# A change to a kernel

A Trainium2 kernel in raw Bass. Each change is traced through the code before it is run; then its result is given, and at the end why.

## The inputs

From the reference program:

~~~python
kernel_name = 'mk_metaformer_d4_conv_nhwc768_r4_ae4983'
~~~

The reference program's inputs, by name, type and shape:

~~~text
x: float32 [4, 16, 16, 192]
L0_conv_qkv_w: float32 [144, 48]
L0_conv_proj_w: float32 [192, 192]
L0_conv_proj_b: float32 [192]
L0_ffn_Wg: float32 [3, 192]
L0_ffn_W1: float32 [3, 192, 768]
L0_ffn_b1: float32 [3, 768]
L0_ffn_W2: float32 [3, 768, 192]
L0_ffn_b2: float32 [3, 192]
L1_conv_w1: complex64 [4, 48, 48]
L1_conv_b1: complex64 [4, 48]
L1_conv_w2: complex64 [4, 48, 48]
L1_conv_b2: complex64 [4, 48]
L1_conv_Wb: float32 [192, 192]
L1_conv_bb: float32 [192]
L1_ffn_w_router: float32 [192, 8]
L1_ffn_wi: float32 [8, 192, 768]
L1_ffn_wo: float32 [8, 768, 192]
L2_conv_w_qkv: float32 [576, 192]
L2_conv_b_qkv: float32 [576]
L2_conv_lora_A: float32 [12, 192]
L2_conv_lora_B: float32 [576, 12]
L2_conv_w_proj: float32 [192, 192]
L2_conv_b_proj: float32 [192]
L2_conv_rel_pos_h: float32 [31, 16]
L2_conv_rel_pos_w: float32 [31, 16]
L2_ffn_Wg: float32 [192, 8]
L2_ffn_W1: float32 [8, 192, 768]
L2_ffn_b1: float32 [8, 768]
L2_ffn_W2: float32 [8, 768, 192]
L2_ffn_b2: float32 [8, 192]
L3_conv_qkv_w: float32 [192, 576]
L3_conv_qkv_b: float32 [576]
L3_conv_FacTu_w: float32 [192, 16]
L3_conv_q_facts_w: float32 [16, 16]
L3_conv_v_facts_w: float32 [16, 16]
L3_conv_FacTv_w: float32 [16, 192]
L3_conv_rel_pos_h: float32 [95, 16]
L3_conv_rel_pos_w: float32 [95, 16]
L3_conv_proj_w: float32 [192, 192]
L3_conv_proj_b: float32 [192]
L3_ffn_Wg: float32 [3, 192]
L3_ffn_W1: float32 [3, 192, 768]
L3_ffn_b1: float32 [3, 768]
L3_ffn_W2: float32 [3, 768, 192]
L3_ffn_b2: float32 [3, 192]
~~~

## The kernel

This version passes the check below. Parts that the changes do not touch are left out, as marked.

~~~python
import itertools
from contextlib import ExitStack
import numpy as np
import concourse.bass as bass
from concourse import mybir
F32 = mybir.dt.float32
F32R = mybir.dt.float32r
I32 = mybir.dt.int32
U32 = mybir.dt.uint32
ALU = mybir.AluOpType
ACT = mybir.ActivationFunctionType
AX_X = mybir.AxisListType.X
P = 128
D = 192
D2 = D - 128
HC = 96
IMGS = 4
SIDE = 16
IMG_TOK = SIDE * SIDE
TOK = IMGS * IMG_TOK
TILES = TOK // P
HEADS = 12
HD = 16
# ... lines 24 to 28 left out
HALF_HEADS = HEADS // 2
PIECES = (0, 4), (4, 6), (6, 10), (10, 12)
# ... lines 31 to 35 left out
E_TOP1, E_MOE = 3, 8
DMA = 16
START = 1
CHUNKS = 3
# ... lines 40 to 42 left out
BEFORE = 2
# ... lines 44 to 48 left out
PAIRS_OF_TILES = TILES // 2
# ... lines 50 to 53 left out
        self.eng, self.sem, self.count, self.base = eng, sem, 0, None
    def step(self, ins):
        self.count += 1
        ins.then_inc(self.sem, 1)
        self.eng.wait_ge(self.sem, self.count if self.base is None else self.base + self.count)
    def enter(self, i, per):
        self.before, self.per, self.count, self.base = self.count, per, 0, i * per + self.count
# ... lines 61 to 63 left out
class Net:
    def __init__(self, nc, ctx, dram):
        self.nc, self.ctx, self.dram, self.sems = nc, ctx, dram, []
        sb = self.sb
# ... lines 68 to 70 left out
        self.x_chan = self.x_wide[0:HC, :, :]
# ... lines 72 to 87 left out
        self.b2 = sb("b2", [P, 2, D])
        self.area = sb("area", [P, 2 * FCH * TOK])
        self.hidden = self.area[:, :].rearrange("p (b f t) -> p b f t", b=2, f=FCH)
        self.psum = ctx.enter_context(nc.psum_tensor("psum", [P, 8, 512], F32))
# ... lines 92 to 103 left out
        self.q_dram = nc.dram_tensor("q_scratch", [2, 2, 3, HC, IMGS, IMG_TOK], F32, kind="Internal").ap()
        self.k_dram = nc.dram_tensor("k_scratch", [2, 2, HC, IMGS, IMG_TOK], F32, kind="Internal").ap()
# ... lines 106 to 108 left out
        self.experts = Experts(self)
# ... lines 110 to 112 left out
    def sb(self, name, shape, dt=F32):
        return self.ctx.enter_context(self.nc.sbuf_tensor(name, shape, dt))
    def sem(self, name):
        self.sems.append(self.nc.alloc_semaphore(name))
        return self.sems[-1]
# ... lines 118 to 134 left out
        self.net, self.l2, self.l3 = net, l2, l3
        d, sb = net.dram, net.sb
        self.first_loaded = net.sem("prep_first_loaded")
        self.loaded_second = net.sem("prep_second_loaded")
        self.loaded = net.sem("prep_loaded")
# ... lines 140 to 142 left out
        self.added = net.sem("prep_lowrank_added")
# ... lines 144 to 172 left out
        ps = self.net.psum
# ... lines 174 to 187 left out
        ps, done = self.net.psum, self.lowrank_ps
# ... lines 189 to 228 left out
class Norm:
    BANKS = (0, 1), (4, 5), (3, 6), (0, 1)
    def __init__(self, net, n, gate=None, split=False):
        tag = f"ln{n}"
        self.net, self.which, self.gate, self.split = net, n % 2, gate, split
        if split:
            self.tokens_high = net.sem(tag + "_tokens_high")
        self.x_chan_ready = net.sem(tag + "_x_chan_ready")
# ... lines 237 to 245 left out
        net = self.net
# ... lines 247 to 252 left out
        net = self.net
# ... lines 254 to 260 left out
    def vector(self, dve, loaded=None):
# ... lines 262 to 270 left out
        net = self.net
# ... lines 272 to 281 left out
        net = self.net
# ... lines 283 to 287 left out
    def route(self, pe, q):
        net, gate = self.net, self.gate
        if q == 0:
            pe.wait_ge(gate.loaded, DMA * len(gate.loads))
        pe.wait_ge(self.x_chan_ready, 2 * q + 2)
# ... lines 293 to 301 left out
        net = self.net
# ... lines 303 to 305 left out
    def take_turned(self, act, q, banks):
        net = self.net
        for half in range(2):
            act.wait_ge(self.turned, 2 * q + half + 1)
            act.copy(net.x_chan[:, half, IMG_TOK * q:IMG_TOK * (q + 1)],
                     net.psum[0:HC, banks[half], 0:IMG_TOK]).then_inc(self.x_chan_ready, 1)
# ... lines 312 to 320 left out
    def split_high(self, act, q):
        net, tiles = self.net, slice(2 * q, 2 * q + 2)
        act.wait_ge(self.normed, q + 1)
        act.copy(net.experts.high[:, tiles, :], net.x_norm[:, tiles, 0:D]).then_inc(self.tokens_high, 1)
    def split_low(self, dve, q):
        net, tiles = self.net, slice(2 * q, 2 * q + 2)
# ... lines 327 to 329 left out
def layer_norm(net, norm, first=None, start=()):
    with net.nc.Block() as block:
        @block.sync
        def _(sp):
            for loads, sem in start:
                start_loads(net, sp, loads, sem)
            if first is not None:
                loads, sem = first
                sp.wait_ge(sem, DMA * len(loads))
# ... lines 339 to 347 left out
def start_loads(net, queue, loads, loaded):
    with net.nc.allow_non_contiguous_dma(reason="a few bias rows"):
        for dst, src in loads:
            queue.dma_start(dst, src).then_inc(loaded, DMA)
# ... lines 352 to 364 left out
        after = 2 * SIDE * HC + 8 * TOK
# ... lines 366 to 377 left out
def attention(net, m, prep=None):
    nc, ps, tag = net.nc, net.psum, m.tag
    sem = net.sem
# ... lines 381 to 386 left out
    loaded = [sem(f"{tag}_heads_loaded{n}") for n in range(len(PIECES))]
# ... lines 388 to 414 left out
    def store(eng, kind, half, part, first, last, done):
        dst = net.k_dram[part, half] if kind == KEY else net.q_dram[part, half, kind]
        src = (parts.high, parts.low)[part][kind][half]
        src = src.bitcast(F32) if part == 0 else src
        eng.dma_start(dst[:, first:last, :], src.rearrange("p (i t) -> p i t", i=IMGS)[:, first:last, :]).then_inc(done, DMA)
    def load_queries(eng, i, piece):
        half, (first, last) = piece // 2, PIECES[piece]
        for at, part, of in ((0, 0, kinds), (K0, 1, kinds), (QROWS, 0, 1)):
            src = net.q_dram[part, half, 0:of, :, i, :].rearrange("k (c n) t -> (k c) n t", n=HALF_HEADS)
            eng.dma_start(q_parts[at:at + HD * of, first:last, :].bitcast(F32),
                          src[:, first - HALF_HEADS * half:last - HALF_HEADS * half, :]).then_inc(loaded[piece], DMA)
    def load_keys(eng, i, piece):
        half, (first, last) = piece // 2, PIECES[piece]
        for at, part in ((0, 0), (K0, 0), (QROWS, 1)):
            src = net.k_dram[part, half, :, i, :].rearrange("(c n) t -> c n t", n=HALF_HEADS)
            eng.dma_start(k_parts[at:at + HD, first:last, :].bitcast(F32),
                          src[:, first - HALF_HEADS * half:last - HALF_HEADS * half, :]).then_inc(loaded[piece], DMA)
# ... lines 432 to 478 left out
    def project_scalar(act):
        for b in range(4):
            half, tc = b // 2, b % 2
            act.wait_ge(qk_ps, b + 1)
            dst, src = parts.query[:, half, 512 * tc:512 * (tc + 1)], ps[0:HC, b, :]
            if m.local:
                dst = dst.rearrange("p (i c t) -> p i c t", i=2, c=2)
                src = src.rearrange("p (i t c) -> p i c t", i=2, c=2)
            act.activation(dst, src, ACT.Identity, bias=m.bq[:, 0, half:half + 1]).then_inc(q_sb, 1)
# ... lines 488 to 507 left out
    def project_vector(dve):
        def keys(b):
            half, tc = b % 2, b // 2
            dve.wait_ge(qk_ps, 4 + b + 1)
            dve.tensor_scalar(parts.keys[:, half, 512 * tc:512 * (tc + 1)], ps[0:HC, 4 + b, :],
                              m.bq[:, 1, half:half + 1], 0.25, ALU.add, ALU.mult).then_inc(k_sb, 1)
        def values(first):
            for b in (first, first + 1):
                dve.wait_ge(v_ps, b + 1)
                dve.tensor_tensor(net.v_tok[:, 2 * b:2 * b + 2, :],
                                  ps[:, 2 + b, 0:2 * D].rearrange("p (t c) -> p t c", t=2),
                                  m.bv[:, :, :].to_broadcast([P, 2, D]), ALU.add).then_inc(v_sb, 1)
# ... lines 520 to 549 left out
    def all_steps(eng, step, peeled=1):
# ... lines 551 to 563 left out
    def store_heads(eng, i, g, done):
        eng.wait_ge(mixed_sb, i * GROUPS + (g + 1))
        src = tiles_of(net.mixed, i).rearrange("p t c -> p (t c)")[
            :, 2 * HD * GH * g:2 * HD * GH * (g + 1)].rearrange("p (n x) -> p n x", n=GH)
        dst = net.o_dram[bass.ds(i, 1), group(g), :, :].rearrange("i n (p t) c -> p (i n) (t c)", t=2)
        eng.dma_start(dst, src).then_inc(done, DMA)
# ... lines 570 to 576 left out
    with nc.Block() as block:
# ... lines 578 to 626 left out
        def _(pe):
# ... lines 628 to 630 left out
            def look(i, s):
                n = i * PAIRS + s
                for piece, (first, _) in enumerate(PIECES):
                    if first == 2 * s:
                        pe.wait_ge(loaded[piece], i * per_load + per_load)
# ... lines 636 to 658 left out
            def step(i, s):
                peeled = isinstance(i, int)
                if peeled and s == 0:
                    pe.wait_ge(const_loaded, consts)
                look(i, s)
                if peeled and s == behind:
                    pe.wait_ge(k_sb, 4)
                    pe.wait_ge(v_sb, 4)
                scores = not peeled or s >= behind
                if scores and behind == 2:
                    score(i * PAIRS + (s - behind), (s - behind) % PAIRS)
                if not peeled or s >= 4:
                    j, g = quad_at(i, s, 2)
                    if s % 2 == 0:
                        mix_quad(j, g)
                    else:
                        turn(j * GROUPS + g)
                if scores and behind == 1:
                    score(i * PAIRS + (s - behind), (s - behind) % PAIRS)
# ... lines 678 to 710 left out
            def step(i, s):
                early = isinstance(i, int)
                if m.local and s % 2 == 1:
                    g = s // 2
                    act.wait_ge(clipped, i * GROUPS + (g + 1))
                    act.activation(m.pad_exp[:, group(g), :], m.pad_arg[:, group(g), :], ACT.Exp).then_inc(pad_exp, 1)
                scores = not early or s >= behind
                if scores and behind == 2:
                    exponential(i * PAIRS + (s - 2), (s - 2) % PAIRS, i * GROUPS + (s - 3) // 2)
                if s % 2 == 0 and (not early or s >= 4):
                    j, g = quad_at(i, s, 2)
                    take_mix(j * GROUPS + g)
                if scores and behind == 1:
                    exponential(i * PAIRS + (s - 1), (s - 1) % PAIRS, i * GROUPS + (s - 2) // 2)
# ... lines 725 to 733 left out
        def _(dve):
# ... lines 735 to 754 left out
            def finish(i, g):
# ... lines 756 to 758 left out
                src = heads[:, :, :, HD].rearrange("p c n -> p n c")
                if m.local:
# ... lines 761 to 764 left out
                    src = sums
# ... lines 766 to 775 left out
            def step(i, s):
                maximum(i, s)
                if behind == 2 and s % 2 == 0 and not isinstance(i, int):
                    finish(i - 1, s // 2)
                if behind == 1 and s % 2 == 1 and (s == 5 or not isinstance(i, int)):
                    finish(*quad_at(i, s, 2))
# ... lines 782 to 792 left out
        def _(pool):
# ... lines 794 to 810 left out
            def step(i, s):
                shift(i, s)
                if isinstance(i, int):
                    store_rest(i + 2, s)
                if isinstance(i, int) and i == 0:
                    return
                if s in (1, 3):
                    stage_v(i, s // 2)
                if m.local and s % 2 == 1:
                    if s == 1:
                        need(pool, stored, (i - 1) * (DMA * GROUPS))
                    store_heads(pool, i - 1, s // 2, stored)
            nc.gpsimd.tensor_tensor(net.x_res[:, :, :], net.x_res[:, :, :],
                                    m.pb[:, :, :].to_broadcast([P, TILES, D]), ALU.add)
            for a, b in ((HD, QROWS), (K0 + HD, P)):
                pool.dma_start(k_parts[a:b, :, :].bitcast(F32), net.onehot_dram[a:b, :].rearrange(
                    "r (u t) -> r u t", u=1).to_broadcast([b - a, HEADS, IMG_TOK])).then_inc(const_loaded, DMA)
            for g in range(GROUPS if m.local else 0):
                pool.dma_start(q_parts[HD:QROWS, group(g), :].bitcast(F32),
                               net.near_dram[:, g:g + 1, :].to_broadcast([2 * SIDE, GH, IMG_TOK])).then_inc(const_loaded, DMA)
# ... lines 831 to 837 left out
                pass
def tile_of(i, k):
    return bass.ds(2 * i + k, 1)
def tiles_of(buf, i):
    return buf[:, bass.ds(2 * i, 2), :]
# ... lines 843 to 849 stand in the diff
    out_ps = net.sem(tag + "_out_psum")
    out_banks = (4, 5, 6, 2)
    with nc.Block() as block:
        @block.sync
        def _(sp):
            for loads, loaded in start:
                start_loads(net, sp, loads, loaded)
# ... lines 857 to 888 left out
        def _(act):
            for b in range(4):
                act.wait_ge(turned, b + 1)
                act.copy(net.x_chan[:, b % 2, 512 * (b // 2):512 * (b // 2 + 1)], ps[0:HC, b, :]).then_inc(turned_sb, 1)
            norm.scalar(act)
        @block.vector
        def _(dve):
            for b in range(4):
                dve.wait_ge(out_ps, b + 1)
                res = net.x_res[:, 2 * b:2 * b + 2, :]
                dve.tensor_tensor(res, ps[:, out_banks[b], 0:2 * D].rearrange("p (t c) -> p t c", t=2), res,
                                  ALU.add).then_inc(norm.res_ready, 1)
                dve.wait_ge(norm.res_ready, b + 1)
                norm.stats(dve, b)
# ... lines 903 to 908 stand in the diff
class Fourier:
    def __init__(self, net):
        sb = net.sb
        self.fwd = sb("dft_fwd", [P, 2, 2 * BINS])
        self.inv = sb("dft_inv", [BHALF, 2, 2, IMG_TOK])
# ... lines 914 to 916 left out
        self.b2 = sb("fourier_b2", [BHALF, 2, D])
# ... lines 918 to 923 left out
    def loads(self, d):
# ... lines 925 to 935 left out
def fourier_mixer(net, f, before, norm, start=()):
    nc, ps = net.nc, net.psum
# ... lines 938 to 950 left out
    with nc.Block() as block:
# ... lines 952 to 956 left out
        def _(pe):
# ... lines 958 to 967 left out
            for n in range(8):
                half = n % 2
                pe.wait_ge(before.x_chan_ready, n + 1)
# ... lines 971 to 1017 left out
        def _(dve):
            before.vector(dve)
            dve.tensor_scalar(f.w2[:, :, 0, :], f.w2[:, :, 2, :], -1.0, None, ALU.mult).then_inc(own, 1)
            for n in range(8):
                dve.wait_ge(spec_sb, n + 1)
                dve.tensor_scalar(f.spec_turn[:, n, 0, :], f.spec[:, n, 1, :], -1.0, None,
                                  ALU.mult).then_inc(spec_turned, 1)
# ... lines 1025 to 1035 left out
            for i in range(IMGS):
                dve.wait_ge(out_ps, i + 1)
                res = net.x_res[:, 2 * i:2 * i + 2, :]
                dve.tensor_tensor(res, ps[:, 2 * i, 0:2 * D].rearrange("p (t c) -> p t c", t=2), res,
                                  ALU.add).then_inc(norm.res_ready, 1)
# ... lines 1041 to 1046 left out
        def _(pool):
            nc.gpsimd.memset(net.zeros[:, :, :], 0.0).then_inc(zeros_ready, 1)
            nc.gpsimd.wait_ge(zeros_ready, 1)
            every = net.sorted_dram[0:E_MOE * SLOTS_MAX, :].rearrange("(n p) f -> p n f", p=P)
            nc.gpsimd.dma_start(every, net.zeros[:, :, :].to_broadcast([P, E_MOE * SLOTS_MAX // P, ROW])).then_inc(slots_zeroed, DMA)
            nc.gpsimd.dma_start(net.sum_dram[TOK:, :].rearrange("(n p) f -> p n f", p=P),
                                net.zeros[:, :, 0:D].to_broadcast([P, SLOTS_MAX // P, D])).then_inc(slots_zeroed, DMA)
            pool.wait_ge(before.normed, PAIRS_OF_TILES)
# ... lines 1055 to 1066 stand in the diff
    expd = sb(tag + "_expd", [P, IMGS, E_TOP1])
    number = sb(tag + "_number", [P, IMGS, E_TOP1])
    small = sb(tag + "_small", [P, 4, IMGS, 1])
    pick = sb(tag + "_pick", [P, IMGS], I32)
    scratch = net.mixed[:, 0:4, :].rearrange("p (b c) f -> p b c f", b=2)
    own = sem(tag + "_chain")
    gate_ready = sem(tag + "_gate_ready")
# ... lines 1074 to 1081 left out
    y_ps = sem(tag + "_y_psum")
    y_added = sem(tag + "_y_added")
    stored = sem(tag + "_stored") if out is not None else None
    w1_d, w2_d, b1_d, b2_d = (d[f"{tag}_{n}"] for n in ("w1", "w2", "b1", "b2"))
    with nc.Block() as block:
        @block.sync
        def _(sp):
# ... lines 1089 to 1094 left out
            def load_second(e, b):
                sp.dma_start(net.w2[:, b, :, :], w2_d[bass.ds(e, 1)].rearrange("e (k p) f -> p (e k) f", p=P)).then_inc(second_loaded[b], DMA)
                sp.dma_start(net.b2[:, b, :], b2_d[bass.ds(e, 1)].to_broadcast([P, D])).then_inc(second_loaded[b], DMA)
# ... lines 1098 to 1102 left out
            with sp.Fori(1, IMGS // 2) as j:
                for b in range(2):
                    sp.wait_ge(hidden_sb, START + j * (2 * FCH) + (b - 1) * FCH)
                    e = load_first(2 * j + b, b)
                    sp.wait_ge(y_added, START + 2 * j + (b - 1))
# ... lines 1108 to 1110 left out
            if out is not None:
                for i in (IMGS - 2, IMGS - 1):
                    sp.wait_ge(y_added, START + i + 1)
# ... lines 1114 to 1116 left out
        def _(pe):
            pe.wait_ge(gate_ready, 1)
# ... lines 1119 to 1124 left out
            pe.sem_inc(y_ps, START)
            pe.wait_ge(diff_ready, 1)
            def hidden_products(i, b):
                pe.wait_ge(first_loaded[b], (i - b) * DMA + 2 * DMA)
                if not isinstance(i, int) or i >= 1:
                    pe.wait_ge(hidden_sb, START + (i - 1) * FCH)
# ... lines 1131 to 1137 left out
            def output_products(i, b):
                pe.wait_ge(hidden_sb, START + i * FCH + FCH)
                pe.wait_ge(y_added, START + (i - b))
# ... lines 1141 to 1145 left out
                ins.then_inc(y_ps, 1)
# ... lines 1147 to 1155 left out
        def _(act):
            act.wait_ge(diff_ready, 1)
            act.activation(expd[:, :, :], logits[:, :, :], ACT.Exp).then_inc(exp_ready, 1)
            act.sem_inc(hidden_sb, START)
            with act.Fori(0, IMGS // 2) as j:
                for b in range(2):
                    act.wait_ge(first_loaded[b], j * (2 * DMA) + 2 * DMA)
                    act.wait_ge(y_ps, START + j * 2)
                    for fc in range(FCH):
                        act.wait_ge(hidden_ps, j * (2 * FCH) + (FCH * b + fc // 2 * 2 + 2))
                        act.activation(net.hidden[:, b, fc, 0:IMG_TOK],
                                       ps[:, 3 * b + fc // 2, IMG_TOK * (fc % 2):IMG_TOK * (fc % 2 + 1)],
                                       ACT.Gelu, bias=net.b1[:, b, fc:fc + 1]).then_inc(hidden_sb, 1)
        @block.vector
        def _(dve):
            dve.sem_inc(y_added, START)
            chain = Chain(dve, own)
            step = chain.step
            most, total, weight, first = (small[:, n, :, :] for n in range(4))
            each = [P, IMGS, E_TOP1]
# ... lines 1176 to 1188 stand in the diff
            step(dve.tensor_reduce(most, logits[:, :, :], AX_X, ALU.max))
            dve.tensor_tensor(logits[:, :, :], logits[:, :, :], most.to_broadcast(each), ALU.subtract).then_inc(diff_ready, 1)
            dve.wait_ge(exp_ready, 1)
            step(dve.tensor_reduce(total, expd[:, :, :], AX_X, ALU.add))
            step(dve.reciprocal(weight, total))
            step(dve.scalar_tensor_tensor(out=expd[:, :, :], in0=logits[:, :, :], scalar=0.0, in1=number[:, :, :],
                                          op0=ALU.is_equal, op1=ALU.mult))
            step(dve.tensor_reduce(first, expd[:, :, :], AX_X, ALU.min))
            dve.tensor_scalar(pick[:, :], first.rearrange("p i u -> p (i u)"), float(E_TOP1), None, ALU.add).then_inc(picked, 1)
            if prep:
                prep.low_rank_sums(dve)
            with dve.Fori(0, IMGS // 2) as j:
                chain.enter(j, 2)
                for b in range(2):
                    i = 2 * j + b
                    dve.wait_ge(y_ps, START + i + 1)
                    dve.wait_ge(second_loaded[b], j * (2 * DMA) + 2 * DMA)
                    y = scratch[:, b, :, :]
                    step(dve.tensor_tensor(y, ps[:, 6 + b, 0:2 * D].rearrange("p (c f) -> p c f", c=2),
                                           net.b2[:, b:b + 1, :].to_broadcast([P, 2, D]), ALU.add))
                    res = net.x_res[:, bass.ds(2 * i, 2), :]
                    dve.scalar_tensor_tensor(out=res, in0=y, scalar=small[:, 2, bass.ds(i, 1), 0], in1=res,
                                             op0=ALU.mult, op1=ALU.add).then_inc(y_added, 1)
                chain.leave(IMGS // 2)
class Gate:
    def __init__(self, net, tag, experts):
        d = net.dram
# ... lines 1216 to 1221 stand in the diff
            spread = CAPACITY if tag == "f1" else SLOTS_MAX
            self.places = net.sb(tag + "_places", [P, 1, spread])
            self.spare = net.sb(tag + "_spare", [P, 2, TILES])
            self.token = net.sb(tag + "_token", [P, TILES])
            self.slot_number = net.sb(tag + "_slot_number", [P, CHUNKS])
            self.loads += [(net.upto[:, 0, :], d["upto"]), (self.token[:, :], d["token"]),
                           (self.slot_number[:, :], d[tag + "_slot_number"]), (self.spare[:, :, :], d[tag + "_spare"]),
                           (self.places[:, :, :], d["places"][0:spread].rearrange("(a u c) -> a u c", a=1, u=1).to_broadcast([P, 1, spread])),
                           (self.base[:, :, :], d[tag + "_base"].rearrange("(a t) e -> a t e", a=1).to_broadcast(each))]
class Experts:
    def __init__(self, net):
# ... lines 1233 to 1238 left out
        self.hidden = cut(P, FCH * SLOTS_MAX).rearrange("p (f s) -> p f s", f=FCH)
# ... lines 1240 to 1252 left out
        ins = pe.matmul(net.psum[0:HC, 2, IMG_TOK * n:IMG_TOK * (n + 1)], m.rel_rows[:, n, :], net.rel_pick[:, :], start=True, stop=True)
# ... lines 1254 to 1261 left out
def moe_feed_forward(net, tag, slots, capacity, gate, norm, following):
    nc, ps, d = net.nc, net.psum, net.dram
    sb, sem, x = net.sb, net.sem, net.experts
    each = [P, TILES, E_MOE]
    with_bias = capacity is None
    R = slots // CHUNKS
# ... lines 1268 to 1271 left out
    logits, expd, number, tmp, kept, before = (
        sb(f"{tag}_{n}", each) for n in ("logits", "expd", "number", "tmp", "kept", "before"))
# ... lines 1274 to 1283 left out
    row_weight, row_token = (sb(f"{tag}_{n}", [P, 2, CHUNKS]) for n in ("row_weight", "row_token"))
# ... lines 1285 to 1296 left out
    round_begun = sem(tag + "_round_begun")
# ... lines 1298 to 1300 left out
    w2_loaded = [sem(f"{tag}_w2_loaded{b}") for b in range(2)]
# ... lines 1302 to 1310 left out
    y_ps = sem(tag + "_y_psum")
    y_sb = sem(tag + "_y_sbuf")
    y_added, added = sem(tag + "_y_added"), sem(tag + "_added")
    round_ended = sem(tag + "_round_ended")
    extra_ready = sem(tag + "_extra_ready")
# ... lines 1316 to 1321 stand in the diff
    reloaded = [sem(f"{tag}_reloaded{q}") for q in range(QUARTERS)]
    sizes = [R] * (CHUNKS - 1) + [used - R * (CHUNKS - 1)]
    ADDS = CHUNKS * DMA
    w1_d, w2_d = d[tag + "_w1"], d[tag + "_w2"]
    W1_LOADS, W2_LOADS = 3, 3 if with_bias else 1
# ... lines 1327 to 1329 left out
    def each_round(eng, body):
        if capacity is not None:
# ... lines 1332 to 1337 left out
    def each_expert(eng, body, first=0, last=E_MOE):
        with eng.Fori(first // 2, last // 2) as j:
            for b in range(2):
                body(2 * j + b, b)
    def rows_of(e, k):
        size = (P, D2)[k]
        if capacity is None:
# ... lines 1345 to 1350 stand in the diff
        return r * PAIRS + (e // 2 if isinstance(e, int) else (e - b) // 2)
    with nc.Block() as block:
        @block.sync
        def _(sp):
            def load_w1(e, b):
                for first, size, at, k in ((0, P, 0, 0), (P, D2, 0, 1), (P, D2, D2, 1)):
                    sp.dma_start(net.w1[at:at + size, b, k, :], w1_d[bass.ds(e, 1), first:first + size, :].rearrange(
                        "e p f -> p (e f)")).then_inc(w1_loaded[b], DMA)
            def load_w2(e, b):
                sp.dma_start(net.w2[:, b, :, :], w2_d[bass.ds(e, 1)].rearrange("e (k p) f -> p (e k) f", p=P)).then_inc(w2_loaded[b], DMA)
                if with_bias:
                    sp.dma_start(net.b1[:, b, :], d[tag + "_b1"][bass.ds(e, 1)].rearrange("e p k -> p (e k)")).then_inc(w2_loaded[b], DMA)
                    sp.dma_start(net.b2[:, b, :], d[tag + "_b2"][bass.ds(e, 1)].to_broadcast([P, D])).then_inc(w2_loaded[b], DMA)
            def load_rows(e, b):
                sp.dma_start(x.rows[0:R, b, :, :], sorted_rows[bass.ds(e, 1)].rearrange(chunked, c=CHUNKS)).then_inc(rows_loaded[b], DMA)
            def one_round(r):
                sp.wait_ge(y_sb, START + 2 * job(r, 0))
# ... lines 1368 to 1374 left out
                with sp.Fori(1, PAIRS) as j:
                    for b in range(2):
                        e = 2 * j + b
                        sp.wait_ge(low_ready, START + job(r, e) - 1)
                        load_w1(e, b)
                        if capacity is None:
                            sp.wait_ge(turned, START + job(r, e) - 1)
                            sp.wait_ge(row_known, START + job(r, e) - 1)
                            load_rows(e, b)
                        sp.wait_ge(y_sb, START + 2 * job(r, e) - 2)
                        load_w2(e, b)
                sp.wait_ge(added, BEFORE + r * E_MOE + E_MOE)
                sp.sem_inc(round_ended, 1)
# ... lines 1388 to 1395 left out
        def _(pe):
# ... lines 1397 to 1426 left out
            pe.sem_inc(turned, START)
            pe.sem_inc(y_ps, START)
            def turn_rows(r, e, b):
                pe.wait_ge(rows_loaded[b], pair(r, e, b) * DMA + DMA)
# ... lines 1431 to 1435 left out
            def pick_rows(r, e):
                for t in range(TILES):
                    pe.wait_ge(slots_marked, START + (r * PICKED_BY_PRODUCT + e) * TILES + (t + 1))
# ... lines 1439 to 1443 left out
            def expert(r, e, b, turn_next=True):
                n = job(r, e)
                pe.wait_ge(low_ready, START + n + 1)
                for fc in range(FCH):
                    pe.wait_ge(hidden_sb, HIDDEN_BANKS + n * FCH + fc - (HIDDEN_BANKS - 1))
                    out = ps[:, 2 + (2 * b + fc) % HIDDEN_BANKS, 0:used]
                    w = w1_parts[:, :, P * fc:P * (fc + 1)]
# ... lines 1451 to 1455 left out
                    ins.then_inc(hidden_ps, 1)
                if turn_next and isinstance(e, int) and e + 1 < PICKED_BY_PRODUCT:
                    pick_rows(r, e + 1)
                elif turn_next:
# ... lines 1460 to 1473 stand in the diff
                if turn_next:
                    pick_rows(r, 0)
                    for first in range(PICKED_BY_PRODUCT):
                        expert(r, first, first % 2)
                    first += 1
                each_expert(pe, lambda e, b: expert(r, e, b, turn_next), first, E_MOE - 2)
# ... lines 1480 to 1485 left out
        def _(act):
            act.wait_ge(diff_ready, 1)
            act.activation(expd[:, :, :], logits[:, :, :], ACT.Exp).then_inc(exp_ready, 1)
            act.sem_inc(hidden_sb, HIDDEN_BANKS)
            def high_w1(r, e, b):
                act.wait_ge(w1_loaded[b], pair(r, e, b) * (W1_LOADS * DMA) + W1_LOADS * DMA)
                act.copy(w1_parts[:, 0:3:2, :], net.w1[:, b, :, :]).then_inc(high_ready, 1)
            def high_rows(r, e):
                if capacity is None:
                    act.wait_ge(turned, START + job(r, e) + 1)
# ... lines 1496 to 1508 left out
            def expert(r, e, b):
                n = job(r, e)
                if with_bias:
                    act.wait_ge(w2_loaded[b], pair(r, e, b) * (W2_LOADS * DMA) + W2_LOADS * DMA)
                for fc in range(FCH):
                    act.wait_ge(hidden_ps, n * FCH + (fc + 1))
                    act.activation(x.hidden[:, fc, 0:used], ps[:, 2 + (2 * b + fc) % HIDDEN_BANKS, 0:used], ACT.Relu,
                                   bias=net.b1[:, b, fc:fc + 1] if with_bias else 0.0).then_inc(hidden_sb, 1)
# ... lines 1517 to 1529 left out
        def _(dve):
            dve.sem_inc(low_ready, START)
            dve.sem_inc(y_sb, START)
            dve.sem_inc(row_known, START)
            dve.sem_inc(slots_marked, START)
            dve.sem_inc(added, BEFORE)
# ... lines 1536 to 1547 left out
            def low_w1(r, e, b):
                dve.wait_ge(high_ready, 2 * job(r, e) + 1)
                dve.tensor_tensor(w1_parts[:, 1:4:2, :], net.w1[:, b, :, :], w1_parts[:, 0:3:2, :], ALU.subtract)
            def low_rows(r, e):
                dve.wait_ge(high_ready, 2 * job(r, e) + 2)
# ... lines 1553 to 1559 left out
            dve.tensor_tensor(L, lps, most.to_broadcast(each), ALU.subtract).then_inc(diff_ready, 1)
# ... lines 1561 to 1566 left out
            dve.tensor_tensor(K, A, B, ALU.add).then_inc(hot_ready, 1)
# ... lines 1568 to 1576 left out
            dve.wait_ge(gate.loaded, DMA * len(gate.loads))
            dve.tensor_copy(net.x_norm[:, :, D], gate.token[:, :]).then_inc(extra_ready, 1)
# ... lines 1579 to 1582 left out
            if capacity is not None:
# ... lines 1584 to 1603 left out
                for first, last in ((0, CHUNKS - 1), (CHUNKS - 1, CHUNKS)):
                    size, n = sizes[first], last - first
# ... lines 1606 to 1613 left out
            if capacity is None:
                step(dve.tensor_copy(before[:, :, :], counts[1]))
                reach = 1
                src, dst = before, kept
                while reach < TILES:
                    dve.tensor_copy(dst[:, 0:reach, :], src[:, 0:reach, :])
                    step(dve.tensor_tensor(dst[:, reach:, :], src[:, reach:, :], src[:, 0:TILES - reach, :], ALU.add))
                    src, dst, reach = dst, src, 2 * reach
# ... lines 1622 to 1629 left out
                dve.sem_inc(counted, 1)
# ... lines 1631 to 1641 left out
            def mark_slots(r, e):
                dve.wait_ge(turned, START + job(r, e))
# ... lines 1644 to 1648 left out
            def know_rows(r, e, b):
                dve.wait_ge(added, BEFORE + job(r, e) - 1)
                one = slice(e, e + 1) if isinstance(e, int) else bass.ds(e, 1)
                if capacity is not None:
                    dve.tensor_copy(row_weight[:, b:b + 1, :], every_weight[:, one, :])
                    dve.tensor_copy(row_index[:, b:b + 1, :], every_index[:, one, :]).then_inc(row_known, 1)
                    return
                dve.wait_ge(rows_loaded[b], pair(r, e, b) * DMA + DMA)
                weight = slice(D + 1 + e, D + 2 + e) if isinstance(e, int) else bass.ds(e + (D + 1), 1)
                dve.tensor_copy(row_weight[:, b, :], x.rows[:, b, :, weight].rearrange("p c u -> p (c u)"))
                dve.tensor_tensor(row_token[:, b:b + 1, :], x.rows[:, b:b + 1, :, D], filled[:, one, :], ALU.mult).then_inc(row_masked, 1)
                dve.wait_ge(row_masked, job(r, e) + 1)
                dve.scalar_tensor_tensor(out=row_index[:, b, :], in0=row_token[:, b, :], scalar=float(ABSENT),
                                         in1=trash[:, :], op0=ALU.add, op1=ALU.min).then_inc(row_known, 1)
            def results(r, e, b):
                if with_bias:
                    dve.wait_ge(w2_loaded[b], pair(r, e, b) * (W2_LOADS * DMA) + W2_LOADS * DMA)
                dve.wait_ge(row_known, START + job(r, e) + 1)
                dve.wait_ge(added, BEFORE + job(r, e) - 1)
                for bank, chunks in ((6, 2), (7, CHUNKS - 2)):
                    first = 2 * (bank - 6)
                    dve.wait_ge(y_ps, START + 2 * job(r, e) + (bank - 5))
                    y = x.y[0:R, b, first:first + chunks, :]
                    sums = ps[0:R, bank, 0:chunks * D].rearrange("p (c f) -> p c f", c=chunks)
                    if with_bias:
                        dve.tensor_tensor(y, sums, net.b2[0:R, b:b + 1, :].to_broadcast([R, chunks, D]), ALU.add).then_inc(bias_added, 1)
                        dve.wait_ge(bias_added, 2 * job(r, e) + (bank - 5))
                    for c in range(first, first + chunks):
                        size = sizes[c]
# ... lines 1678 to 1683 stand in the diff
                    at, ok, row, w = place, keep[:, :, :], slot[:, :, :], now[:, :, :]
                    step(dve.tensor_scalar(ok, at, float(slots), None, ALU.is_le))
                    step(dve.scalar_tensor_tensor(out=ok, in0=at, scalar=0.0, in1=ok, op0=ALU.is_gt, op1=ALU.mult))
                    step(dve.tensor_tensor(row, at, first_slot, ALU.add))
                    step(dve.tensor_tensor(row, row, ok, ALU.mult))
                    step(dve.tensor_tensor(w, ok, spare[:, :, :], ALU.mult))
                    step(dve.tensor_tensor(w, spare[:, :, :], w, ALU.subtract))
                    dve.tensor_tensor(to_row[:, :, :], row, w, ALU.add).then_inc(rows_picked, 1)
                    dve.wait_ge(rows_picked, r + 1)
                    step(dve.tensor_scalar(at, at, float(slots), None, ALU.subtract))
                    number_of = gate.slot_number[:, :].rearrange("p (u c) -> p u c", u=1).to_broadcast([P, E_MOE, CHUNKS])
                    step(dve.tensor_tensor(filled[:, :, :], number_of, left[:, :, :].to_broadcast([P, E_MOE, CHUNKS]), ALU.is_lt))
                    step(dve.tensor_scalar(left[:, :, :], left[:, :, :], float(slots), None, ALU.subtract))
                    dve.wait_ge(slots_marked, START + r * (PICKED_BY_PRODUCT * TILES))
                    step(dve.tensor_scalar(K, K, float(slots), None, ALU.subtract))
                def next_and_this(e, b):
# ... lines 1700 to 1702 left out
                    results(r, e, b)
                if capacity is None:
                    mark_slots(r, 0)
                    low_w1(r, 0, 0)
                    low_rows(r, 0)
                    for e in range(1, PICKED_BY_PRODUCT):
                        mark_slots(r, e)
# ... lines 1710 to 1716 stand in the diff
            table_of_heads(net, dve, table_ps)
            norm.vector(dve, reloaded)
# ... lines 1719 to 1726 stand in the diff
                                            x.y[0:size, b, c, :], None, compute_op=ALU.add).then_inc(y_added, DMA)
                pool.wait_ge(y_added, job(r, e) * ADDS + ADDS)
                pool.sem_inc(added, 1)
            def one_round(r):
                if capacity is None:
                    pool.wait_ge(rows_picked, r + 1)
                    pool.sem_inc(round_begun, 1)
                    for t in range(TILES):
# ... lines 1735 to 1741 stand in the diff
    with ExitStack() as ctx:
        net = Net(nc, ctx, dram)
        l0, l2, l3 = (Mixer(net, t) for t in ("l0", "l2", "l3"))
        l0.pad_neg = net.sb("pad_neg", [P, GROUPS, 2])
        l0.pad_count = net.sb("pad_count", [P, HEADS, 2])
        l0.pad_arg = net.sb("pad_arg", [P, HEADS, 2])
        l0.pad_exp = net.sb("pad_exp", [P, HEADS, 2])
        fourier = Fourier(net)
        prep = Preparation(net, l0, l2, l3, fourier)
        load_input(net, l0, prep)
        norm = Norm(net, 0)
# ... lines 1753 to 1759 stand in the diff
        norm = Norm(net, 3, gate)
        fourier_mixer(net, fourier, Norm(net, 2), norm, [(gate.loads, gate.loaded)])
        norm = Norm(net, 4)
        moe_feed_forward(net, "f1", SLOTS_CAPPED, CAPACITY, gate, norm, l2)
        net.recycle_semaphores()
        attention(net, l2)
        gate = Gate(net, "f2", E_MOE)
        norm = Norm(net, 5, gate, split=True)
        attention_output(net, l2, norm, [(gate.loads, gate.loaded)])
        norm = Norm(net, 6)
        moe_feed_forward(net, "f2", SLOTS_MAX, None, gate, norm, l3)
# ... lines 1771 to 1777 stand in the diff
    pos = np.arange(IMG_TOK)
    row, col = pos // SIDE, pos % SIDE
    s = np.arange(SIDE)
    onehot = np.concatenate([s[:, None] == row, s[:, None] == col]).astype(np.float32)
# ... lines 1782 to 1786 left out
    for g in range(GROUPS):
        dil = g + 1
        for n, at in enumerate((row, col)):
# ... lines 1790 to 1822 left out
def laid_out(inp):
# ... lines 1824 to 1850 left out
    b1, b2 = (a[f"L1_conv_b{n}"].view(np.float32).reshape(D, 2) for n in (1, 2))
# ... lines 1852 to 1873 left out
~~~

## The check

Each version is built for the chip and then run in the instruction-level simulator with its race detector on. The run must end, and the outputs must be finite and agree with the reference within bounds. A version can fail by a data race, a semaphore race, a deadlock, NaN or inf, wrong values, a read of memory that it has not written, or a refusal by the build. The simulator fills memory that was never written with NaN and refuses most reads of bytes that still belong to an earlier tile.

## Change 1, to the kernel above

~~~diff
--- before.py
+++ after.py
@@ -843,7 +843,7 @@
 def reread_image(net, m, eng, i):
     src = net.o_dram[i].rearrange("n t c -> (n t c)").rearrange("(t p c) -> p t c", p=P, c=D)
     eng.dma_start(net.mixed[:, 2 * i:2 * i + 2, :], src).then_inc(m.reread[i], DMA)
-def attention_output(net, m, norm, start=()):
+def attention_output(net, m, norm, start=(), mean=None):
     nc, ps, tag = net.nc, net.psum, m.tag
     turned = net.sem(tag + "_mix_turned")
     turned_sb = net.sem(tag + "_mix_sbuf")
@@ -903,6 +903,10 @@
                 if b > 0:
                     norm.normalise(dve, b - 1)
             norm.normalise(dve, 3)
+            if mean is not None:
+                for q in range(PAIRS_OF_TILES - 1):
+                    dve.wait_ge(norm.x_chan_ready, 2 * q + 2)
+                    sum_of_image(net, dve, mean, q)
             if norm.split:
                 for q in range(PAIRS_OF_TILES):
                     norm.split_low(dve, q)
@@ -1055,12 +1059,14 @@
             nc.gpsimd.tensor_tensor(net.x_res[:, :, :], net.x_res[:, :, :],
                                     f.bb[:, :, :].to_broadcast([P, TILES, D]), ALU.add).then_inc(bias_in, 1)
             pool.wait_ge(slots_zeroed, 2 * DMA)
+def sum_of_image(net, dve, mean, i):
+    return dve.tensor_reduce(mean[:, :, i], net.x_chan[:, :, IMG_TOK * i:IMG_TOK * (i + 1)], AX_X, ALU.add)
 def top1_feed_forward(net, tag, gate, prep=None, out=None):
     nc, ps, d = net.nc, net.psum, net.dram
     sb, sem = net.sb, net.sem
     NE = IMGS * E_TOP1
     wg = gate.w
-    mean = sb(tag + "_mean", [HC, 2, IMGS])
+    mean = gate.mean
     gate_in = sb(tag + "_gate_in", [HC, 2, IMGS, E_TOP1])
     ones = sb(tag + "_ones", [HC, P])
     logits = sb(tag + "_logits", [P, IMGS, E_TOP1])
@@ -1176,13 +1182,11 @@
             dve.memset(ones[:, :], 1.0)
             for e in range(E_TOP1):
                 dve.memset(number[:, :, e:e + 1], float(e - E_TOP1))
-            step(dve.tensor_reduce(mean[:, :, :], net.x_chan[:, :, :].rearrange("p k (i t) -> p k i t", i=IMGS), AX_X, ALU.add))
+            step(sum_of_image(net, dve, mean, IMGS - 1))
             dve.wait_ge(gate.loaded, DMA * len(gate.loads))
-            for e in range(E_TOP1):
-                for k in range(2):
-                    ins = dve.tensor_scalar(gate_in[:, k, :, e], mean[:, k, :], wg[:, k, e:e + 1], None, ALU.mult)
-                    if (e, k) == (E_TOP1 - 1, 1):
-                        ins.then_inc(gate_ready, 1)
+            dve.tensor_tensor(gate_in[:, :, :, :], mean.rearrange("p k (i u) -> p k i u", u=1).to_broadcast([HC, 2, IMGS, E_TOP1]),
+                              wg.rearrange("p k (u e) -> p k u e", u=1).to_broadcast([HC, 2, IMGS, E_TOP1]),
+                              ALU.mult).then_inc(gate_ready, 1)
             dve.wait_ge(gate_ps, 1)
             step(dve.tensor_scalar(logits[:, :, :], ps[:, 0, 0:NE].rearrange("p (i e) -> p i e", i=IMGS),
                                    1.0 / IMG_TOK, None, ALU.mult))
@@ -1216,6 +1220,8 @@
         self.w = net.sb(tag + "_gate_w", [HC, 2, experts])
         self.loaded = net.sem(tag + "_gate_loaded")
         self.loads = [(self.w[:, :, :], d[tag + "_wg"].rearrange("(k p) e -> p k e", p=HC))]
+        if experts == E_TOP1:
+            self.mean = net.sb(tag + "_mean", [HC, 2, IMGS])
         if experts == E_MOE:
             each = [P, TILES, E_MOE]
             self.base = net.sb(tag + "_base", each)
@@ -1316,6 +1322,7 @@
     extra_ps = sem(tag + "_extra_psum")
     row_masked, row_known = sem(tag + "_row_masked"), sem(tag + "_row_known")
     bias_added = sem(tag + "_bias_added")
+    last_ps, last_biased, last_sb = (sem(f"{tag}_last_{n}") for n in ("psum", "biased", "sbuf"))
     sum_begun = sem(tag + "_sum_begun")
     table_ps = sem(tag + "_table_psum")
     slots_marked, slots_used = sem(tag + "_slots_marked"), sem(tag + "_slots_used")
@@ -1345,6 +1352,8 @@
             return ps[0:size, k, 0:used]
         every = x.all[0:size, k, e:e + 1, :, :] if isinstance(e, int) else x.all[0:size, k, bass.ds(e, 1), :, :]
         return every.rearrange("p e t c -> p (e t c)")
+    def products_of_last(c, size):
+        return ps[0:size, (6, 7, 2)[c], 0:D]
     def job(r, e):
         return r * E_MOE + e
     def pair(r, e, b):
@@ -1460,14 +1469,20 @@
                     turn_rows(r, e + 1, 1 - b)
                 pe.wait_ge(y_sb, START + 2 * n)
                 pe.wait_ge(w2_loaded[b], pair(r, e, b) * (W2_LOADS * DMA) + W2_LOADS * DMA)
+                is_last = isinstance(e, int) and e == E_MOE - 1
                 for c in range(CHUNKS):
+                    out = products_of_last(c, R) if is_last else ps[0:R, 6 + c // 2, D * (c % 2):D * (c % 2 + 1)]
                     for fc in range(FCH):
                         if c == 0:
                             pe.wait_ge(hidden_sb, HIDDEN_BANKS + n * FCH + (fc + 1))
-                        ins = pe.matmul(ps[0:R, 6 + c // 2, D * (c % 2):D * (c % 2 + 1)], x.hidden[:, fc, R * c:R * (c + 1)],
+                        ins = pe.matmul(out, x.hidden[:, fc, R * c:R * (c + 1)],
                                         net.w2[:, b, fc, :], start=(fc == 0), stop=(fc == FCH - 1))
-                    if c > 0:
+                    if is_last:
+                        ins.then_inc(last_ps, 1)
+                    elif c > 0:
                         ins.then_inc(y_ps, 1)
+                if is_last:
+                    pe.sem_inc(y_ps, 2)
             def one_round(r):
                 turn_next = capacity is None
                 first = 0
@@ -1678,6 +1693,23 @@
                         src = x.y[0:size, b, c, :] if with_bias else sums[0:size, c - first, :]
                         ins = dve.tensor_scalar(x.y[0:size, b, c, :], src, row_weight[0:size, b, c:c + 1], None, ALU.mult)
                     ins.then_inc(y_sb, 1)
+            def results_of_last(r):
+                e, b = E_MOE - 1, 1
+                if with_bias:
+                    dve.wait_ge(w2_loaded[b], pair(r, e, b) * (W2_LOADS * DMA) + W2_LOADS * DMA)
+                dve.wait_ge(row_known, START + job(r, e) + 1)
+                dve.wait_ge(added, BEFORE + job(r, e) - 1)
+                for c, size in enumerate(sizes):
+                    dve.wait_ge(last_ps, r * CHUNKS + (c + 1))
+                    y, src = x.y[0:size, b, c, :], products_of_last(c, size)
+                    if with_bias:
+                        dve.tensor_tensor(y, src, net.b2[0:size, b, :], ALU.add).then_inc(last_biased, 1)
+                        dve.wait_ge(last_biased, r * CHUNKS + (c + 1))
+                        src = y
+                    dve.tensor_scalar(y, src, row_weight[0:size, b, c:c + 1], None, ALU.mult).then_inc(last_sb, 1)
+                dve.wait_ge(last_sb, r * CHUNKS + CHUNKS)
+                dve.sem_inc(bias_added, 2)
+                dve.sem_inc(y_sb, 2)
             def one_round(r):
                 if capacity is None:
                     chain.enter(r, ROUND_STEPS)
@@ -1710,7 +1742,7 @@
                 each_expert(dve, next_and_this, 0, E_MOE - 2)
                 next_and_this(E_MOE - 2, 0)
                 know_rows(r, E_MOE - 1, 1)
-                results(r, E_MOE - 1, 1)
+                results_of_last(r)
                 if capacity is None:
                     assert chain.count == ROUND_STEPS
             each_round(dve, one_round)
@@ -1719,8 +1751,12 @@
         @block.gpsimd
         def _(pool):
             def add_rows(r, e, b):
+                is_last = isinstance(e, int) and e == E_MOE - 1
                 for c, size in enumerate(sizes):
-                    if c != 1:
+                    if is_last:
+                        pool.wait_ge(last_sb, r * CHUNKS + (c + 1))
+                        pool.sem_inc(round_begun, 1)
+                    elif c != 1:
                         pool.wait_ge(y_sb, START + 2 * job(r, e) + (2 if c else 1))
                         pool.sem_inc(round_begun, 1)
                     pool.indirect_dma_start(net.sum_dram[:, :], bass.IndirectOffsetOnAxis(ap=row_index[0:size, b, c:c + 1], axis=0),
@@ -1735,7 +1771,9 @@
                         for k in range(2):
                             pool.indirect_dma_start(net.sorted_dram[:, :], bass.IndirectOffsetOnAxis(ap=to_row[:, k, t:t + 1], axis=0),
                                                     net.x_norm[:, t, :], None).then_inc(dispatched, DMA)
-                each_expert(pool, lambda e, b: add_rows(r, e, b))
+                each_expert(pool, lambda e, b: add_rows(r, e, b), 0, E_MOE - 2)
+                for e in (E_MOE - 2, E_MOE - 1):
+                    add_rows(r, e, e % 2)
             pool.wait_ge(sum_begun, DMA)
             each_round(pool, one_round)
 def metaformer(nc, dram, out):
@@ -1753,7 +1791,7 @@
         layer_norm(net, norm, first=(prep.second, prep.loaded_second), start=[(prep.second, prep.loaded_second)])
         attention(net, l0, prep)
         norm, gate = Norm(net, 1), Gate(net, "f0", E_TOP1)
-        attention_output(net, l0, norm, [(gate.loads, gate.loaded)])
+        attention_output(net, l0, norm, [(gate.loads, gate.loaded)], gate.mean)
         top1_feed_forward(net, "f0", gate, prep)
         net.recycle_semaphores()
         gate = Gate(net, "f1", E_MOE)
@@ -1771,7 +1809,7 @@
         net.recycle_semaphores()
         attention(net, l3)
         norm, gate = Norm(net, 7), Gate(net, "f3", E_TOP1)
-        attention_output(net, l3, norm, [(gate.loads, gate.loaded)])
+        attention_output(net, l3, norm, [(gate.loads, gate.loaded)], gate.mean)
         top1_feed_forward(net, "f3", gate, out=out)
         net.recycle_semaphores()
 def constants():
~~~

### Trace

1. Hunks in order.
- `attention_output` gains `mean`. After `norm.normalise(dve, 3)`, DVE waits `norm.x_chan_ready` and reduces images 0..2.
- New `sum_of_image`: `net.x_chan` slice [96,2,256] to `mean[:, :, i]` [96,2].
- `top1_feed_forward` takes `gate.mean`, reduces only image 3, and builds `gate_in` with one broadcast `tensor_tensor`.
- `Gate` allocates `_mean` for `E_TOP1`.
- The MoE gets semaphores `last_ps`, `last_biased`, `last_sb`.
- `products_of_last` places chunks 0, 1, 2 in banks 6, 7, 2.
- PE `expert` increments `last_ps` per chunk for expert 7, then `pe.sem_inc(y_ps, 2)`.
- DVE gets `results_of_last`. Pool waits `last_sb` for expert 7, with experts 6 and 7 peeled.
- `metaformer` passes `gate.mean` twice.

2. Early means. `take_turned` raises `x_chan_ready` once per half, so image q is complete at 2q+2: values 2, 4, 6 for q = 0, 1, 2. DVE waits for exactly these. Could ACT's copy of image 3 overlap the reduction of image 2? It can in time, but the columns are 768:1024 against 512:768. The DVE wait comes after all four normalisations, so PE and ACT need nothing further from DVE to reach 6. No cycle forms.

3. Are means 0..2 visible to the product? They are unsignalled DVE writes in an earlier block. `step(sum_of_image(net, dve, mean, IMGS - 1))` then waits on a later instruction of the same strict-FIFO engine before `gate_in` is formed. Columns 0, 1, 2 and 3 all have a writer before the read.

4. New product. `mean` is viewed as [96,2,4,1] broadcast over e, and `wg` as [96,2,1,3] broadcast over i. Element (k,i,e) is mean[k,i]*wg[k,e], as in the removed loops. There are three free dims, within the three-pattern form. Both inputs and the output start at partition 0 of SBUF. `.rearrange` is called directly on a tensor, and the language description shows `tensor.rearrange(...)`, so it stands. `gate_ready` still rises once, on the instruction that writes all of `gate_in`.

5. PE counts for expert 7 in round 0, n = 7. PE waits `y_sb` START+14, meaning the results of expert 6 are out of banks 6 and 7. Chunk 0 goes to bank 6, `last_ps` = 1; chunk 1 to bank 7, 2; chunk 2 to bank 2, 3. DVE waits for 1, 2, 3 respectively. Each group lies alone in its bank with `start` on fc = 0, and 192 fp32 columns fit in 512. DVE reading bank 6 while PE writes bank 7 is legal. The old layout had chunks 0 and 1 together in bank 6.

6. Is bank 2 free when chunk 2 starts? It is one of the hidden banks, `2 + (2 * b + fc) % HIDDEN_BANKS`. During c = 0, PE waits `hidden_sb` up to HIDDEN_BANKS + n*FCH + FCH, so ACT has finished all its reads of expert 7's banks. The entry into bank 2 is therefore ordered.

7. `pe.sem_inc(y_ps, 2)` runs on the sequencer and may precede matmul completion. Can it satisfy a wait early? Expert 6 needs START+13 and START+14, and those waits were passed before `y_sb` reached START+14, which PE waited for. Expert 7's data is guarded by `last_ps`. In the next round the first target is START+17, reached only by a new matmul. That is harmless.

8. DVE and Pool. `last_sb` rises 1, 2, 3 and Pool sends each chunk at its own value. With bias, `last_biased` is waited at r*3+c+1 before the scaling reads y. `dve.sem_inc(y_sb, 2)` follows the wait for all three, bringing it to START+16. `bias_added` gets 2, keeping 16 per round. Pool's experts are 0..5 in the loop, then 6 and 7 with b = 0 and 1. Pool now raises `round_begun` 17 times in these adds instead of 16; no waiter on it is printed, so nothing is claimed there.

9. Exit from bank 2 within a looping MoE. PE's next expert 0 waits `low_ready` START+8(r+1)+1. DVE raises that from work placed after `results_of_last(r)`. The next round's hidden write to bank 2 is ordered.

10. Exit from bank 2 after the final round. The printed table product is `pe.matmul(net.psum[0:HC, 2, IMG_TOK * n:IMG_TOK * (n + 1)], m.rel_rows...)`: PE writes bank 2, columns from 0, partitions 0..95. DVE takes the result with `table_of_heads(net, dve, table_ps)` right after its rounds. The call on PE is in left-out lines, but its place is bounded. A table written before the rounds would be overwritten by hidden products in bank 2. A table written after PE's norm transposes would block, since DVE waits for the table before `norm.vector`. So it lies between PE's last expert and those transposes.

11. What would order it against the new reads? In the old code the last non-PE access to bank 2 was ACT's hidden read, already covered by `hidden_sb`; no wait on DVE was needed. Now DVE reads bank 2 for chunk 2, after handling banks 6 and 7, with bias round trips in f2. PE ends expert 7 with only `sem_inc`, and the diff adds no wait on `last_sb` or `y_sb` after it. PE program order puts the table after chunk 2's write, but says nothing of DVE's read. Table columns 0:256 overlap product columns 0:192 on the same partitions. The Trainium skill's PSUM page says TensorE writing and VectorE reading one bank and quadrant together raises a collision, and that semaphores must guard the bank. A guard inside the unprinted table helper cannot be excluded, though the old code did not need it.

12. Space: `_mean` moves its allocation and does not grow. The three semaphores add to a total that cannot be formed from the printed lines.

13. Weighing. The mean path, the counters and the early Pool adds close. The open place is chunk 2's bank 2: DVE's read in `results_of_last` against PE's table product, reached first at the end of f1. The forecast is a data race on that bank, with the left-out PE tail as the main doubt.

Verdict before the run: it fails with a data race (chance of passing: 27 in 100).

### Result

The version failed with a data race.

~~~text
PsumBankConflict: PSUM bank conflict (core 0): DVE READ(psum) and the earlier PE WRITE(psum) both use PSUM bank 2, partitions 0-31, and nothing orders them: the earlier instruction is PE instruction #1201 and engine DVE is only synchronized with PE instructions through #1199.
Prior Instruction I-3048 :  PE Matmult out=[dt.float32@psum_set+1280:[[4096, 96], [1, 256]]] in=[dt.float32@rel_pick_set:[[256, 31], [1, 256]], dt.float32@l2_rel_rows_set+96:[[192, 31], [1, 96]]] start_tensor_calc=True stop_tensor_calc=True tile_size=(32, 128) tile_position=(0, 0)  update:S[f1_table_psum]++1
Current Instruction I-3499 : DVE TensorScalarPtr wait:S[f1_last_psum]>=3 out=[dt.float32@area_set+9792:[[12288, 96], [1, 192]]] in=[dt.float32@psum_set+1024:[[4096, 96], [1, 192]], dt.float32@f1_row_weight_set+5:[[6, 96], [1, 1]]] op0=AluOpType.mult reverse0=False op1=AluOpType.bypass reverse1=False apply_transpose=False is_tensor_scalar_addr=False is_scalar_tensor_tensor=False is_tensor_tensor_scan=False negate_second_output=False  update:S[f1_last_sbuf]++1
~~~

## Trying a fix

Steps 10 and 11 found this fault: DVE I-3499 reads bank 2 at `f1_last_psum` 3, and PE #1201, raising `f1_table_psum`, writes it unordered. PE must wait for DVE's third `last_sb`; a wait inside `expert` covers every round's exit.

~~~diff
--- before.py
+++ after.py
@@ -1484,4 +1484,5 @@
                 if is_last:
                     pe.sem_inc(y_ps, 2)
+                    pe.wait_ge(last_sb, r * CHUNKS + CHUNKS)
             def one_round(r):
                 turn_next = capacity is None
~~~

`last_sb` reaches r * CHUNKS + CHUNKS only when DVE has finished reading banks 6, 7 and 2, so the table product follows those reads. DVE's three chunks need only `last_ps` increments that PE has already issued, so no cycle is visible, and no semaphore is added. The doubt is what the stop in f1 hid: the biased f2 rounds, the extra `round_begun` increments and left-out waits. Chance of passing: 86 in 100.

The patched version passed the check.

The run confirms that ordering PE behind `last_sb` clears the reported pair; on a chip the patch was not run. It cures the fault: without bias DVE's last scaling is itself the read of bank 2. With bias the last read is the bias addition, so there the wait also holds PE behind a scaling that reads only SBUF. The forecast's "need only `last_ps` increments" is false: `results_of_last` also waits for `row_known`, `added` and, with bias, `w2_loaded` and `last_biased`. A wait on `y_sb` at `START + 2 * n + 2` would serve there too (not run).

## Why change 1 failed

The rule is the Trainium skill's PSUM page: TensorE writing while VectorE reads one bank and quadrant raises `PSUM_COLLISION` and mostly gives wrong read data, disjoint columns included. Before the change chunk 2 lay in bank 7, and `hidden_sb` covered bank 2. A chip would be harmed when the two overlap in time (not run). The n = 0 matmul could also overwrite unread sums (not run).

The trace in hindsight. The forecast was right. Steps 10 and 11 decided it: the table product's bank, its bounded place on PE after the last expert, and the missing wait on DVE's read of chunk 2.

The reported PE write is the n = 1 matmul, columns 256 to 511. Step 11's byte overlap with columns 0:192 belongs to n = 0, which the message does not name. Step 10 rested on left-out PE lines and inferred the order by exclusion. The result settles it, and with it step 11's doubt about a guard in the unprinted table helper: none orders the pair. Step 8 left the extra `round_begun` increment open; the patched version has it too, so it fails nothing in the simulator.

To carry over. When a change places a product in a PSUM bank that earlier had a different reader, find the next TensorE write to that bank, in whatever helper follows. Where the two share a 32-partition quadrant, check that the write is ordered after the new reader, even where the columns differ.
